# A change to a kernel

A Trainium2 kernel in raw Bass. Each change is traced through the code before it is run; then its result is given, and at the end why.

## The inputs

From the reference program:

~~~python
kernel_name = 'mk_perceiver_d1_seqx_r2_258c3a'
~~~

The reference program's inputs, by name, type and shape:

~~~text
x: float32 [16, 64, 512]
ctx_1024: float32 [16, 1601, 512]
mask_BxSxS2_ik1: int32 [16, 64, 1601]
L0_xattn_gamma: float32 [512]
L0_xattn_beta: float32 [512]
L0_attn_W_qkv: float32 [1536, 512]
L0_attn_W_out: float32 [512, 512]
L0_ffn_router_w: float32 [8, 512]
L0_ffn_expert_w1: float32 [8, 2048, 512]
L0_ffn_expert_w2: float32 [8, 512, 2048]
~~~

## The kernel

This version passes the check below. Parts that the changes do not touch are left out, as marked.

~~~python
from contextlib import ExitStack
import concourse.bass as bass
from concourse import mybir
ALU = mybir.AluOpType
ACT = mybir.ActivationFunctionType
AX = mybir.AxisListType
F32 = mybir.dt.float32
F32R = mybir.dt.float32r
I32 = mybir.dt.int32
P = 128
BATCH, SEQ, D = 16, 64, 512
T = 1601
TILES = BATCH * SEQ // P
KC = D // P
BLK = 512
CHUNKS = -(-T // P)
T_REST = T - (CHUNKS - 1) * P
NBLK = -(-T // BLK)
EXPERTS, FFN = 8, 2048
FB = FFN // BLK
FC = FFN // P
WB, WBLK = 2 * FB, KC * BLK
TOP_K = 2
TOKENS = TILES * P
SLOTS = (TOP_K * TOKENS + EXPERTS * (P - 1)) // P
ROOM = TOKENS // P + 1
PLACES = EXPERTS * ROOM
ROW = 16
WIDTHS = (288, 320, 288, 272, 256, 248, 240, 240)
MORE = 15
WIDEST = max(WIDTHS)
KINDS = WIDTHS + (P,)
LAG = 2
RING = 4
UP_BANKS = 3
TURN = 7
SCALE = float(D) ** -0.5
EPS = 1e-5
MASKED = -9000000000000000.0
LIMIT = 2.0 ** 53
HUGE = 3.0e38
GUESS = float(0x5F3759DF)
NEWTON = 3
C_ID, C_TRI, C_ONE, C_ME, C_SPARE, C_EXP = 0, P, 2 * P, 3 * P, 3 * P + 1, 3 * P + 2
C_ROOM = C_EXP + EXPERTS
C_SLOT = C_ROOM + EXPERTS
C_END = C_SLOT + SLOTS * EXPERTS
LOADED_TURNED = 3
PV_ORDER = [NBLK - 1] + list(range(NBLK - 1))
BANKS = 4
RESTS = 3
LAST = TILES - 1
def fill_order():
    for which in ("wq", "wk", "m"):
        for n in range(KC):
            yield which, 0, n
    for kind in ("xq", "rest0", "rest1", "qr"):
        yield kind, 0, 0
    for which in ("wv", "vo"):
        for n in range(KC):
            yield which, 0, n
    for kind in ("xq", "rest0", "rest1"):
        yield kind, 1, 0
    for r in range(1, TILES):
        for n in range(NBLK):
            yield "p", r - 1, n
        for kind, t in (("logit", r - 3), ("xn", r - 2), ("qr", r), ("rank", r - 3), ("g", r - 2), ("s", r - 2),
                        ("u", r - 2), ("pt", r - 2), ("out", r - 2), ("xq", r + 1), ("rest0", r + 1),
                        ("rest1", r + 1), ("xr", r - 2)):
            if 0 <= t < TILES:
                yield kind, t, 0
    for n in range(NBLK):
        yield "p", LAST, n
    for kind, t in (("logit", LAST - 2), ("xn", LAST - 1), ("rank", LAST - 2), ("g", LAST - 1), ("s", LAST - 1),
                    ("u", LAST - 1), ("pt", LAST - 1), ("xn", LAST), ("out", LAST - 1), ("g", LAST), ("s", LAST),
                    ("u", LAST), ("xr", LAST - 1), ("pt", LAST), ("logit", LAST - 1), ("out", LAST),
                    ("rank", LAST - 1), ("xr", LAST), ("logit", LAST), ("rank", LAST)):
        yield kind, t, 0
FILLS = list(fill_order())
FILL = {key: i for i, key in enumerate(FILLS)}
def by_act(kind, t, n):
    if kind == "xn":
        return t != LAST
    return n % 2 == 0 if kind in ("wq", "wk", "m") else kind not in ("out", "qr", "logit", "rank", "pt")
ACTS = [by_act(kind, t, n) for kind, t, n in FILLS]
def filled_at(kind, t, n=0):
    return FILL[kind, t, n] + 1
def copied_at(kind, t, n=0):
    i = FILL[kind, t, n]
    return ACTS[i], ACTS[:i + 1].count(ACTS[i])
def bank_at(kind, t, n=0):
    return NBLK + FILL[kind, t, n] % BANKS
def bank_before(kind, t, n=0):
    i = FILL[kind, t, n]
    return copied_at(*FILLS[i - BANKS]) if i >= BANKS else None
def scored_at(j, blk):
    return j * (NBLK - 1) + blk + 1
def summed_at(j, blk):
    return j * NBLK + PV_ORDER.index(blk) + 1
class Steps:
    def __init__(self, engine, semaphore):
        self.engine, self.semaphore, self.before, self.n = engine, semaphore, 0, 0
    def then_next(self, instruction):
        instruction.then_inc(self.semaphore, 1)
        self.n += 1
        self.engine.wait_ge(self.semaphore, self.before + self.n)
    def enter(self, turn, per_turn):
        self.start = self.before + self.n
        self.before, self.n, self.per_turn = turn * per_turn + self.start, 0, per_turn
    def leave(self, turns):
        assert self.n == self.per_turn, self.n
        self.before, self.n = self.start + turns * self.per_turn, 0
def tiles_in(width):
    return [(a, min(P, width - a)) for a in range(0, width, P)]
PER_CHUNK = [FC] * len(KINDS)
PER_BLOCK = [WB] * len(KINDS)
PER_WINDOW = [1] * len(KINDS)
PER_TILE = [len(tiles_in(width)) for width in KINDS]
PER_THIRD = [[int(len(tiles_in(width)) > t) for width in KINDS] for t in range(3)]
PER_TURNED = [2 * int(width > 2 * P) for width in KINDS]
PER_TURNED_TILE = [len(tiles_in(width)) * int(width > 2 * P) for width in KINDS]
class Window:
    def __init__(self, kind, turn=None):
        self.kind, self.turn, self.width = kind, turn, KINDS[kind]
        self.tiles = tiles_in(self.width)
        self.turned = self.width > 2 * P
        self.par, self.ring = kind % 2, kind % 4
    def at(self, per_window, k=0):
        base = sum(per_window[:self.kind]) + k
        return base if self.turn is None else self.turn * per_window[self.kind] + base
STATIC = [Window(kind) for kind in range(EXPERTS)]
def block_due(w, c):
    if c % 2:
        return None
    if c < 8:
        return w, 4 + c // 2
    return (w + 1, c // 2 - 4) if w + 1 < EXPERTS else None
def yb_of(w, t):
    return (w.at(PER_TILE, t)) % 2 if w.turn is None else 0
def adds_before(w, half):
    if w.turn is None:
        return (w.at(PER_TILE) + 1 - half) // 2
    return STATIC_ADDS[half] + (w.turn if half == 0 else 0)
STATIC_ADDS = [(sum(PER_TILE[:EXPERTS]) + 1 - half) // 2 for half in range(2)]
def turn_bank(w, t):
    return TURN if w.kind or t == 0 else UP_BANKS + t - 1
def y_bank(w, t):
    return UP_BANKS + 2 * w.par + t
def y_free(w):
    same = [v for v in STATIC[:w.kind] if not v.turned and (w.turned or v.par == w.par)]
    return same[-1].at(PER_TILE, len(same[-1].tiles)) if same else 0
def build(nc, x, ctx_in, ctx_turned, mask, gamma, beta, w_qkv, w_out, w_router, w1, w2, consts, acc):
    tokens_x = nc.dram_tensor("tokens_x", (TOKENS + P, D), F32, kind="Internal").ap()
    slots_m = nc.dram_tensor("slots_m", (PLACES * P, ROW), F32, kind="Internal").ap()
    with ExitStack() as stack:
        def sb(name, shape, dt=F32):
            return stack.enter_context(nc.sbuf_tensor(name, shape, dt))
        def sem(name):
            return stack.enter_context(nc.semaphore(name))
# ... lines 160 to 165 left out
        with nc.sbuf_tensor("arena", [P, 45704], F32) as arena:
            pass
        with (nc.sbuf_tensor("before_raw", [P, 13312], F32), nc.sbuf_tensor("w_raw_a", [P, 6, WBLK], F32) as w_raw_a,
              nc.sbuf_tensor("w_raw_b", [P, 2, WBLK], F32) as w_raw_b):
# ... lines 170 to 205 left out
        xn = arena[:, 4096:4608]
        xnT = view(4608, KC, P)
        gT = view(5120, KC, P)
        uu = arena[:, 5632:6144]
        xr = [arena[:, 6144 + i * D:6144 + (i + 1) * D] for i in range(2)]
        xrT = view(7168, KC, P)
# ... lines 212 to 239 left out
        stats, mv, rstd = small[:, 0:6], small[:, 6:8], small[:, 8:9]
        var, half = small[:, 9:10], small[:, 18:19]
        top, negtop = small[:, 10:11], small[:, 12:14]
        rowsum, inv = small[:, 14:16], small[:, 16:17]
        own_top, own_negtop = small[:, 30:31], small[:, 31:32]
        own_sum, own_inv = small[:, 32:33], small[:, 33:34]
        at = [0]
        def rt(*dims):
            n = dims[0] * (dims[1] if len(dims) == 2 else 1)
            a = route[:, at[0]:at[0] + n]
            at[0] += n
            return a.rearrange("p (a b) -> p a b", a=dims[0]) if len(dims) == 2 else a
        logit, logit2, tmp, rank = rt(EXPERTS), rt(EXPERTS), rt(EXPERTS), rt(EXPERTS)
# ... lines 253 to 257 left out
        best, low, posf, token = rt(TOP_K), rt(1), rt(TOP_K), rt(1)
        ratio = [rt(1) for _ in range(2)]
        pos = [rt(TOP_K).bitcast(I32) for _ in range(2)]
        meta = [rt(TOP_K, ROW) for _ in range(2)]
        meta_i = [m.bitcast(I32) for m in meta]
# ... lines 263 to 275 left out
        ps = stack.enter_context(nc.psum_tensor("ps", [P, 8 * BLK], F32))
        def bank(i, n=1):
            return ps[:, i * BLK:(i + n) * BLK]
# ... lines 279 to 293 left out
        exp_done = sem("exp_done")
# ... lines 295 to 301 left out
        xn_ready = sem("xn_ready")
        top_ready = sem("top_ready")
        xn2_ready = sem("xn2_ready")
        picked, ratio_ready = sem("picked"), sem("ratio_ready")
        pos_ready = sem("pos_ready")
        sent, acc_set = sem("sent"), sem("acc_set")
        count_done = sem("count_done")
        places_free = sem("places_free")
# ... lines 310 to 316 left out
        x_turned, x_high_ready, x_ready = sem("x_turned"), sem("x_high_ready"), sem("x_ready")
        up_done, gelu_done = sem("up_done"), sem("gelu_done")
        h_high_ready, h_ready = sem("h_high_ready"), sem("h_ready")
        down_done = sem("down_done")
        yT_by_act, yT_by_dve = sem("yT_by_act"), sem("yT_by_dve")
        y_turned, y_ready = sem("y_turned"), sem("y_ready")
        added = [sem(f"added{half}") for half in range(2)]
        block = stack.enter_context(nc.Block())
        def in_use(eng):
            return eng.value_load(used[0:1, :], min_val=0, max_val=MORE)
        def load_block(eng, e, j):
            w, n = (w2, j // 2) if j % 2 else (w1, j // 2)
            eng.dma_start(w_raw[j], w[bass.ds(e, 1), :, n * WBLK:(n + 1) * WBLK].rearrange("o p n -> p (o n)")
                          ).then_inc(raw_here[j], 16)
        def wait_past(eng, semaphore, value):
            if not isinstance(value, int) or value > 0:
                eng.wait_ge(semaphore, value)
        def tile_of(j):
            return res[:, j * D:(j + 1) * D]
        def runs(j):
            return 0 <= j < TILES
        def carry_waits(dve):
            dve.memset(small[:, 20:21], 0.0)
        def carry_pool_waits(pool, own, column=22):
            if not isinstance(own.before, int) or own.before + own.n >= 1:
                pool.wait_ge(own.semaphore, own.before + own.n)
            pool.tensor_tensor(small[:, column:column + 1], small[:, 21:22], small[:, 21:22], ALU.add
                               ).then_inc(own.semaphore, 1)
            own.n += 1
        def wait_copied(eng, kind, t, n=0):
            act, count = copied_at(kind, t, n)
            eng.wait_ge(copied[act], count)
        @block.sync
        def _(sp):
            def load_ctx(p, blk):
                if p == LAST:
                    sp.wait_ge(scored, scored_at(LAST, blk))
                elif p >= 1:
                    sp.wait_ge(pv_block, summed_at(p - 1, blk))
                for b in range(2):
                    sp.dma_start((ctxb_last if p == LAST else ctxb)[blk][:, b, :, :],
                                 ctx_in[2 * p + b, blk * BLK:(blk + 1) * BLK, :].rearrange("(p c) d -> p c d", p=P)
                                 ).then_inc((ctx_last_here if p == LAST else ctx_here)[blk], 16)
            def load_rest(p):
                if p >= RESTS:
                    sp.wait_ge(pv_block, summed_at(p - RESTS, NBLK - 1))
                for b in range(2):
                    sp.dma_start(rest[p % RESTS][0:T_REST, b, :], ctx_in[2 * p + b, (CHUNKS - 1) * P:T, :]
                                 ).then_inc(rest_here[p % RESTS], 16)
            def load_turned(p, blk):
                if p >= 1:
                    sp.wait_ge(scored, scored_at(p - 1, blk))
                for b in range(2):
                    sp.dma_start(ctxT[blk][:, b, :, :], ctx_turned[2 * p + b, :, LOADED_TURNED - 1 - blk, :, :]
                                 ).then_inc(ctxT_here[blk], 16)
            def load_mask(p):
                if p >= 1:
                    sp.wait_ge(bound_ready, p)
                sp.dma_start(mask_sb, mask[p * P:(p + 1) * P, :]).then_inc(mask_in, 16)
            def store_sum(t):
                act, count = copied_at("out", t)
                sp.wait_ge(copied[act], count)
                sp.dma_start(acc[t * P:(t + 1) * P, :], tile_of(t)).then_inc(acc_set, 16)
            def store_token(t):
                sp.wait_ge(xn2_ready, t + 1)
                sp.dma_start(tokens_x[t * P:(t + 1) * P, :], xr[t % 2]).then_inc(x_out[t % 2], 16)
# ... lines 383 to 448 left out
            with sp.If(more > 0):
                with sp.Fori(0, MORE) as i:
                    with sp.If(more > i):
                        w = Window(EXPERTS, i)
                        e = sp.value_load(more_e[0:1, bass.ds(i, 1)], min_val=0, max_val=EXPERTS - 1)
                        sp.wait_ge(up_done, w.at(PER_CHUNK))
                        sp.wait_ge(down_done, w.at(PER_CHUNK))
                        for j in range(WB):
                            load_block(sp, e, j)
        @block.gpsimd
        def _(pool):
            own = Steps(pool, p_own)
            def bounds(p):
                pool.wait_ge(mask_in, p * 16 + 16)
                if p >= 1:
                    wait_copied(pool, "qr", p - 1)
                carry_pool_waits(pool, own)
                pool.tensor_scalar(bound, mask_sb, 0, MASKED - LIMIT, ALU.is_equal, ALU.mult).then_inc(bound_ready, 1)
            def add_bias(j):
                pool.wait_ge(xq_ready, j + 1)
                carry_pool_waits(pool, own)
                pool.tensor_tensor(tile_of(j), tile_of(j), bet, ALU.add).then_inc(biased, 1)
            def places_kept(t):
                pool.wait_ge(sent, t * (16 * TOP_K))
                if t < TILES:
                    pool.tensor_tensor(small[:, 40 + t:41 + t], small[:, 21:22], small[:, 21:22], ALU.add
                                       ).then_inc(places_free, 1)
            def send(t):
                par = t % 2
                if t >= 1:
                    places_kept(t)
                pool.wait_ge(pos_ready, t + 1)
                carry_pool_waits(pool, own)
                for n in range(TOP_K):
                    where = bass.IndirectOffsetOnAxis(ap=pos[par][:, n:n + 1], axis=0)
# ... lines 484 to 487 left out
            for n in range(2):
                pool.memset(small[:, 24 + n:25 + n], 0.0).then_inc(places_free, 1)
            bounds(0)
            pool.wait_ge(gb_in, 32)
# ... lines 492 to 554 left out
        def _(pe):
            att_ps = bank(NBLK - 1)
            def open_fill(kind, t, n=0):
                if (prev := bank_before(kind, t, n)) is not None:
                    act, count = prev
                    pe.wait_ge(copied[act], count)
                return bank(bank_at(kind, t, n))
            def turn_weights(kind, raw, hc):
                o = open_fill(kind, 0, hc)
                for k in range(KC):
                    mm = pe.transpose(o[:, k * P:(k + 1) * P], raw[:, k, hc * P:(hc + 1) * P], ident)
                mm.then_inc(filled, 1)
            def fold(kind, left, right):
                for m in range(KC):
                    o = open_fill(kind, 0, m)
                    for hc in range(KC):
                        mm = pe.matmul(o, left[:, hc, m * P:(m + 1) * P], right[:, hc, :],
                                       start=(hc == 0), stop=(hc == KC - 1))
                    mm.then_inc(filled, 1)
            def turn_rows(kind, t, rows):
                o = open_fill(kind, t)
                for k in range(KC):
                    mm = pe.transpose(o[:, k * P:(k + 1) * P], rows[:, k * P:(k + 1) * P], ident)
                mm.then_inc(filled, 1)
            def turn_query(p):
                pe.wait_ge(xq_ready, p + 1)
                turn_rows("xq", p, xq)
            def turn_rest(p):
                pe.wait_ge(rest_here[p % RESTS], p // RESTS * 32 + 32)
                for b in range(2):
                    o = open_fill(f"rest{b}", p)
                    for k in range(KC):
                        mm = pe.transpose(o[:, k * P:k * P + T_REST], rest[p % RESTS][0:T_REST, b, k * P:(k + 1) * P],
                                          ident[0:T_REST, 0:T_REST])
                    mm.then_inc(filled, 1)
# ... lines 590 to 600 left out
            def rest_scores(p):
                wait_copied(pe, "rest1", p)
                o = open_fill("qr", p)
                for k in range(KC):
                    for b in range(2):
                        mm = pe.matmul(o[64 * b:64 * b + 64, 0:T_REST], xqT[:, k, 64 * b:64 * b + 64],
                                       ctxT_rest[:, b, k, :], start=(k == 0), stop=(k == KC - 1))
                mm.then_inc(filled, 1)
            def turn_prob(j):
                pe.wait_ge(exp_done, j + 1)
                for n, blk in enumerate(PV_ORDER):
                    o = open_fill("p", j, n)
                    for c in range(4 * blk, min(4 * blk + 4, CHUNKS)):
                        m = P if c < CHUNKS - 1 else T_REST
                        rows = prob_by_row[:, blk, c % 4, :] if blk < NBLK - 1 else prob[:, c * P:T]
                        mm = pe.transpose(o[0:m, (c % 4) * P:(c % 4 + 1) * P], rows, ident)
                    mm.then_inc(filled, 1)
# ... lines 618 to 638 left out
            def turn_first(t):
                pe.wait_ge(xn_ready, t + 1)
                turn_rows("xn", t, xn)
            def keys(t):
                wait_copied(pe, "xn", t)
                o = open_fill("g", t)
                for hc in range(KC):
                    for k in range(KC):
                        mm = pe.matmul(o[:, hc * P:(hc + 1) * P], scores_w[:, k, hc * P:(hc + 1) * P], xnT[:, k, :],
                                       start=(k == 0), stop=(k == KC - 1))
                mm.then_inc(filled, 1)
            def own_scores(t):
                wait_copied(pe, "g", t)
                o = open_fill("s", t)
                for k in range(KC):
                    mm = pe.matmul(o[:, 0:P], gT[:, k, :], xnT[:, k, :], start=(k == 0), stop=(k == KC - 1))
                mm.then_inc(filled, 1)
            def values(t):
                wait_copied(pe, "xn", t)
                o = open_fill("u", t)
                for k in range(KC):
                    mm = pe.matmul(o, xnT[:, k, :], values_w[:, k, :], start=(k == 0), stop=(k == KC - 1))
                mm.then_inc(filled, 1)
            def turn_own_probs(t):
                wait_copied(pe, "s", t)
                o = open_fill("pt", t)
                pe.transpose(o[:, 0:P], pr, ident).then_inc(filled, 1)
            def weigh(t):
                wait_copied(pe, "pt", t)
                wait_copied(pe, "u", t)
                o = open_fill("out", t)
                pe.matmul(o, prT, uu, start=True, stop=True).then_inc(filled, 1)
            def turn_second(t):
                pe.wait_ge(xn2_ready, t + 1)
                turn_rows("xr", t, xr[t % 2])
            def router(t):
                wait_copied(pe, "xr", t)
                if t == 0:
                    pe.wait_ge(rw_in, 16)
                o = open_fill("logit", t)
                for k in range(KC):
                    mm = pe.matmul(o[:, 0:EXPERTS], xrT[:, k, :], rw_sb[:, k, :], start=(k == 0), stop=(k == KC - 1))
                mm.then_inc(filled, 1)
            def ranks(t):
                par = t % 2
                pe.wait_ge(picked, t + 1)
                o = open_fill("rank", t)[:, 0:EXPERTS]
                pe.matmul(o, before_me, both[par], start=True, stop=False)
                pe.matmul(o, ones, cum[t], start=False, stop=True).then_inc(filled, 1)
# ... lines 688 to 757 left out
            keys(LAST)
            own_scores(LAST)
            values(LAST)
            turn_second(LAST - 1)
            turn_own_probs(LAST)
            router(LAST - 1)
            weigh(LAST)
            ranks(LAST - 1)
            turn_second(LAST)
            router(LAST)
            ranks(LAST)
            for kind, t, n in FILLS[-BANKS:]:
                wait_copied(pe, kind, t, n)
            pe.matmul(bank(6)[:, 0:EXPERTS], ones, cum[TILES], start=True, stop=True).then_inc(count_done, 1)
            def turn_x(w, t):
                a, m = w.tiles[t]
                pe.wait_ge(x_here[t], w.at(PER_THIRD[t], 1) * 16)
                if w.kind:
                    pe.wait_ge(x_ready, w.at(PER_TILE, t))
                o = bank(turn_bank(w, t))
                for k in range(KC):
                    mm = pe.transpose(o[:, k * P:k * P + m], xg[t][0:m, k * P:(k + 1) * P], ident[0:m, 0:m])
                mm.then_inc(x_turned, 1)
# ... lines 781 to 808 left out
            def down(w, c):
                f, q = divmod(c, 4)
                pe.wait_ge(h_ready, w.at(PER_CHUNK, c + 1))
                if q == 0:
                    pe.wait_ge(w_ready, w.at(PER_BLOCK, 2 * f + 2))
# ... lines 814 to 831 left out
                        pe.matmul(o, h_high[:, a:a + m], high[:, cols], start=first, stop=False)
                        pe.matmul(o, h_high[:, a:a + m], low[:, cols], start=False, stop=False)
                        mm = pe.matmul(o, h_low[:, a:a + m], high[:, cols], start=False, stop=final)
                mm.then_inc(down_done, 1)
            for t in range(len(STATIC[0].tiles)):
                turn_x(STATIC[0], t)
            for w in STATIC:
# ... lines 839 to 869 left out
        def _(act):
            def copy_fill(kind, t, dst, n=0, shown=None):
                act.wait_ge(filled, filled_at(kind, t, n))
                o = bank(bank_at(kind, t, n))
                act.copy(dst, shown(o) if shown else o).then_inc(copied[True], 1)
            def by_chunk(o):
                return o.rearrange("p (k t) -> p k t", k=KC)
            def copy_query(p):
                act.wait_ge(filled, filled_at("xq", p))
                act.mul(xqT, by_chunk(bank(bank_at("xq", p))), SCALE).then_inc(copied[True], 1)
            def copy_rest(p):
                for b in range(2):
                    copy_fill(f"rest{b}", p, ctxT_rest[:, b, :, :], shown=lambda o: by_chunk(o)[:, :, 0:T_REST])
            def copy_probs(j):
                for n, blk in enumerate(PV_ORDER):
                    if blk < NBLK - 1:
                        copy_fill("p", j, probT[:, 4 * blk:4 * blk + 4, :], n, lambda o: o.rearrange("p (c q) -> p c q", c=4))
                    else:
                        copy_fill("p", j, probT[0:T_REST, CHUNKS - 1, :], n, lambda o: o[0:T_REST, 0:P])
            def exps(j):
                act.wait_ge(negtop_ready, j + 1)
                nc.scalar.activation(prob, prob, ACT.Exp, bias=negtop[:, j % 2:j % 2 + 1], scale=1.0,
                                     accum_out=rowsum[:, j % 2:j % 2 + 1]).then_inc(exp_done, 1)
            def own_exps(t):
                act.wait_ge(top_ready, t + 1)
                if t == 0:
                    act.wait_ge(pr_clear, 1)
                else:
                    act.wait_ge(filled, filled_at("pt", t - 1))
                o = bank(bank_at("s", t))
                for b in range(2):
                    q = slice(64 * b, 64 * b + 64)
                    e = nc.scalar.activation(pr[q, 64 * b:64 * b + 64], o[q, 64 * b:64 * b + 64], ACT.Exp,
                                             bias=own_negtop[q, :], scale=SCALE, accum_out=own_sum[q, :])
                e.then_inc(copied[True], 1)
            def gate_exp(t):
                act.wait_ge(picked, t + 1)
                nc.scalar.activation(ratio[t % 2], ratio[t % 2], ACT.Exp).then_inc(ratio_ready, 1)
            def split_high(w, j):
                act.wait_ge(raw_here[j], w.at([1] * len(KINDS), 1) * 16)
                act.copy(w_high[j], w_raw[j]).then_inc(w_high_ready, 1)
# ... lines 911 to 942 left out
                if runs(r - 2):
                    copy_fill("xr", r - 2, xrT, shown=by_chunk)
            copy_probs(LAST)
            copy_fill("xn", LAST - 1, xnT, shown=by_chunk)
            gate_exp(LAST - 2)
            for j in range(2):
                split_high(STATIC[0], j)
            copy_fill("g", LAST - 1, gT, shown=by_chunk)
            own_exps(LAST - 1)
            copy_fill("u", LAST - 1, uu)
            act.wait_ge(pv_block, NBLK * TILES)
            copy_fill("g", LAST, gT, shown=by_chunk)
            own_exps(LAST)
            copy_fill("u", LAST, uu)
            copy_fill("xr", LAST - 1, xrT, shown=by_chunk)
            split_high(STATIC[0], 2)
            gate_exp(LAST - 1)
            copy_fill("xr", LAST, xrT, shown=by_chunk)
            split_high(STATIC[0], 3)
            gate_exp(LAST)
            def gelu(w, c):
                act.wait_ge(up_done, w.at(PER_CHUNK, c + 1))
                wait_past(act, h_ready, w.at(PER_CHUNK, c - 1))
                nc.scalar.activation(hid[:, c % 2, 0:w.width], bank(c % UP_BANKS)[:, 0:w.width], ACT.Gelu).then_inc(gelu_done, 1)
            def high_h(w, c):
                act.wait_ge(gelu_done, w.at(PER_CHUNK, c + 1))
                wait_past(act, down_done, w.at(PER_CHUNK, c - RING + 1))
                act.copy(h_ring[:, c % RING, 0, 0:w.width], hid[:, c % 2, 0:w.width]).then_inc(h_high_ready, 1)
            def high_x(w, t):
                a, m = w.tiles[t]
                act.wait_ge(x_turned, w.at(PER_TILE, t + 1))
                act.copy(xT_parts[w.par][0][:, :, a:a + m], bank(turn_bank(w, t)).rearrange("p (k t) -> p k t", k=KC)[:, :, 0:m]
                         ).then_inc(x_high_ready, 1)
            def keep_y(w):
                act.wait_ge(down_done, w.at(PER_CHUNK, FC))
                wait_past(act, y_turned, w.at(PER_TURNED_TILE))
                for d in range(2):
                    act.copy(yT[:, d, 0:w.width], bank(UP_BANKS + d)[:, 0:w.width]).then_inc(yT_by_act, 1)
# ... lines 981 to 1008 left out
        @block.vector
        def _(dve):
            own = Steps(dve, v_own)
            def rsqrt_start(v, variance):
                own.then_next(dve.tensor_scalar(v, variance, EPS, None, ALU.add))
                own.then_next(dve.tensor_scalar(rstd.bitcast(I32), v.bitcast(I32), -0.5, GUESS, ALU.mult, ALU.add))
                own.then_next(dve.tensor_scalar(v, v, -0.5, None, ALU.mult))
            def rsqrt_step(v):
                own.then_next(dve.scalar_tensor_tensor(out=half, in0=rstd, scalar=rstd, in1=v,
                                                       op0=ALU.mult, op1=ALU.mult))
                own.then_next(dve.scalar_tensor_tensor(out=rstd, in0=half, scalar=1.5, in1=rstd,
                                                       op0=ALU.add, op1=ALU.mult))
            def moments(src):
                carry_waits(dve)
                own.then_next(dve.bn_stats(stats, src))
                carry_waits(dve)
                own.then_next(dve.bn_aggr(mv, stats))
            def normalize(dst, src):
                moments(src)
                rsqrt_start(var, mv[:, 1:2])
                for _ in range(NEWTON):
                    rsqrt_step(var)
                return dve.tensor_scalar(dst, src, mv[:, 0:1], rstd, ALU.subtract, ALU.mult)
            def copy_fill(kind, n, dst):
                dve.wait_ge(filled, filled_at(kind, 0, n))
                dve.tensor_copy(dst, bank(bank_at(kind, 0, n))).then_inc(copied[False], 1)
            def queries(p):
                dve.wait_ge((x_in, x1_in, x_rest_in)[min(p, 2)], 16)
                if p >= 1:
                    dve.wait_ge(filled, filled_at("xq", p - 1))
                normalize(xq, tile_of(p)).then_inc(xq_ready, 1)
            def softmax(j):
                dve.wait_ge(bound_ready, j + 1)
                if j >= 1:
                    dve.wait_ge(filled, filled_at("p", j - 1, NBLK - 1))
                for a, b, blk in ((0, 2 * BLK, 1), (2 * BLK, 3 * BLK, 2)):
                    dve.wait_ge(scored, scored_at(j, blk))
                    dve.scalar_tensor_tensor(out=prob[:, a:b], in0=bound[:, a:b], scalar=LIMIT, in1=ps[:, a:b],
                                             op0=ALU.add, op1=ALU.min).then_inc(masked, 1)
                dve.wait_ge(filled, filled_at("qr", j))
                dve.scalar_tensor_tensor(out=prob[:, 3 * BLK:T], in0=bound[:, 3 * BLK:T], scalar=LIMIT,
                                         in1=bank(bank_at("qr", j))[:, 0:T_REST], op0=ALU.add, op1=ALU.min
                                         ).then_inc(copied[False], 1)
                dve.wait_ge(masked, j * 2 + 2)
                wait_copied(dve, "qr", j)
                own.then_next(dve.tensor_reduce(top, prob, AX.X, ALU.max))
                dve.tensor_scalar(negtop[:, j % 2:j % 2 + 1], top, -1.0, None, ALU.mult).then_inc(negtop_ready, 1)
            def attended(j):
                dve.wait_ge(pv_block, j * NBLK + NBLK)
                moments(bank(NBLK - 1))
                own.then_next(dve.reciprocal(inv, rowsum[:, j % 2:j % 2 + 1]))
                own.then_next(dve.tensor_scalar(var, mv[:, 1:2], inv, inv, ALU.mult, ALU.mult))
                rsqrt_start(var, var)
                for _ in range(NEWTON):
                    rsqrt_step(var)
                own.then_next(dve.tensor_tensor(rstd, rstd, inv, ALU.mult))
                dve.scalar_tensor_tensor(out=att, in0=bank(NBLK - 1), scalar=mv[:, 0:1], in1=gam,
                                         op0=ALU.subtract, op1=ALU.mult).then_inc(att_read, 1)
                dve.wait_ge(att_read, j + 1)
                dve.wait_ge(biased, j + 1)
                dve.scalar_tensor_tensor(out=tile_of(j), in0=att, scalar=rstd, in1=tile_of(j),
                                         op0=ALU.mult, op1=ALU.add).then_inc(res1, 1)
            def first_norm(t):
                dve.wait_ge(res1, t + 1)
                if t == 0:
                    dve.wait_ge(zero_out, 32)
                if t >= 1:
                    dve.wait_ge(filled, filled_at("xn", t - 1))
                normalize(xn, tile_of(t)).then_inc(xn_ready, 1)
            def tops(t):
                dve.wait_ge(filled, filled_at("s", t))
                o = bank(bank_at("s", t))
                for b in range(2):
                    q = slice(64 * b, 64 * b + 64)
                    own.then_next(dve.tensor_reduce(own_top[q, :], o[q, 64 * b:64 * b + 64], AX.X, ALU.max))
                dve.tensor_scalar(own_negtop, own_top, -SCALE, None, ALU.mult).then_inc(top_ready, 1)
            def copy_pt(t):
                wait_copied(dve, "s", t)
                own.then_next(dve.reciprocal(own_inv, own_sum))
                dve.wait_ge(filled, filled_at("pt", t))
                dve.tensor_copy(prT, bank(bank_at("pt", t))[:, 0:P]).then_inc(copied[False], 1)
            def second_norm(t):
                dve.wait_ge(filled, filled_at("out", t))
                dve.scalar_tensor_tensor(out=tile_of(t), in0=bank(bank_at("out", t)), scalar=own_inv,
                                         in1=tile_of(t), op0=ALU.mult, op1=ALU.add).then_inc(copied[False], 1)
                wait_copied(dve, "out", t)
                if t >= 2:
                    dve.wait_ge(filled, filled_at("xr", t - 2))
                    dve.wait_ge(x_out[t % 2], t // 2 * 16)
                normalize(xr[t % 2], tile_of(t)).then_inc(xn2_ready, 1)
            def route_first(t):
                par = t % 2
                dve.wait_ge(filled, filled_at("logit", t))
                dve.tensor_copy(logit, bank(bank_at("logit", t))[:, 0:EXPERTS]).then_inc(copied[False], 1)
                wait_copied(dve, "logit", t)
                src = logit
                for n in range(TOP_K):
                    own.then_next(dve.tensor_reduce(best[:, n:n + 1], src, AX.X, ALU.max))
                    own.then_next(dve.scalar_tensor_tensor(out=tmp, in0=src, scalar=best[:, n:n + 1], in1=expert_key,
                                                           op0=ALU.is_equal, op1=ALU.mult))
                    own.then_next(dve.tensor_reduce(low, tmp, AX.X, ALU.min))
                    own.then_next(dve.tensor_scalar(pick[par][n], tmp, low, None, ALU.is_equal))
                    if n == 0:
                        own.then_next(dve.scalar_tensor_tensor(out=logit2, in0=pick[par][0], scalar=-HUGE, in1=logit,
                                                               op0=ALU.mult, op1=ALU.add))
                        src = logit2
                own.then_next(dve.tensor_tensor(ratio[par], best[:, 1:2], best[:, 0:1], ALU.subtract))
                own.then_next(dve.tensor_tensor(both[par], pick[par][0], pick[par][1], ALU.add))
                dve.tensor_tensor(cum[t + 1], cum[t], both[par], ALU.add).then_inc(picked, 1)
            def route_second(t):
                par = t % 2
                dve.wait_ge(places_free, t + 1)
                dve.wait_ge(filled, filled_at("rank", t))
                dve.tensor_tensor(rank, bank(bank_at("rank", t))[:, 0:EXPERTS], room_row, ALU.add).then_inc(copied[False], 1)
                wait_copied(dve, "rank", t)
                own.then_next(dve.tensor_tensor(ranked, picks[par],
                                                rank.unsqueeze(1).to_broadcast([P, TOP_K, EXPERTS]), ALU.mult))
                own.then_next(dve.tensor_reduce(posf, ranked, AX.X, ALU.add))
                own.then_next(dve.tensor_copy(pos[par], posf))
                own.then_next(dve.tensor_copy(meta_i[par][:, :, 1], token.to_broadcast([P, TOP_K])))
                dve.wait_ge(ratio_ready, t + 1)
                own.then_next(dve.tensor_scalar(low, ratio[par], 1.0, None, ALU.add))
                own.then_next(dve.reciprocal(meta[par][:, 0, 0:1], low))
                own.then_next(dve.tensor_tensor(meta[par][:, 1, 0:1], ratio[par], meta[par][:, 0, 0:1], ALU.mult))
                dve.tensor_scalar(token, token, float(P), None, ALU.add).then_inc(pos_ready, 1)
                dve.wait_ge(pos_ready, t + 1)
            def split_low(w, j):
                dve.wait_ge(w_high_ready, w.at(PER_BLOCK, j + 1))
                dve.tensor_tensor(w_low[j], w_raw[j], w_high[j].bitcast(F32), ALU.subtract).then_inc(w_ready, 1)
            queries(0)
            dve.memset(zeros[:], 0.0).then_inc(zero_set, 1)
# ... lines 1140 to 1158 left out
            for r in range(1, TILES):
                if runs(r - 3):
                    route_first(r - 3)
                softmax(r)
                if runs(r - 3):
                    route_second(r - 3)
                if runs(r + 1):
                    queries(r + 1)
                if runs(r - 2):
# ... lines 1168 to 1172 left out
            route_first(LAST - 2)
            for j in range(2):
                split_low(STATIC[0], j)
            route_second(LAST - 2)
            attended(LAST)
            tops(LAST - 1)
            first_norm(LAST)
            copy_pt(LAST - 1)
            dve.wait_ge(filled, filled_at("xn", LAST))
            dve.tensor_copy(xnT, bank(bank_at("xn", LAST)).rearrange("p (k t) -> p k t", k=KC)).then_inc(copied[False], 1)
            second_norm(LAST - 1)
            tops(LAST)
            copy_pt(LAST)
            route_first(LAST - 1)
            second_norm(LAST)
            route_second(LAST - 1)
            route_first(LAST)
            route_second(LAST)
            dve.wait_ge(count_done, 1)
            own.then_next(dve.tensor_copy(count, bank(6)[:, 0:EXPERTS]))
            own.then_next(dve.scalar_tensor_tensor(out=key, in0=count, scalar=float(EXPERTS), in1=expert_key,
# ... lines 1194 to 1204 left out
            own.then_next(dve.tensor_copy(order_i, order_f))
            dve.tensor_scalar(row_i, order_f, float(ROOM * P), None, ALU.mult).then_inc(order_ready, 1)
            def count_more():
                own.then_next(dve.tensor_tensor(pairs2, pairs, count.unsqueeze(1).to_broadcast(by_pair), ALU.mult))
# ... lines 1209 to 1237 left out
            def low_h(w, c):
                dve.wait_ge(h_high_ready, w.at(PER_CHUNK, c + 1))
                dve.tensor_tensor(h_ring[:, c % RING, 1, 0:w.width], hid[:, c % 2, 0:w.width],
                                  h_ring[:, c % RING, 0, 0:w.width].bitcast(F32), ALU.subtract).then_inc(h_ready, 1)
            def low_x(w, t):
                a, m = w.tiles[t]
                dve.wait_ge(x_high_ready, w.at(PER_TILE, t + 1))
                dve.tensor_tensor(xT_parts[w.par][1][:, :, a:a + m], bank(turn_bank(w, t)).rearrange("p (k t) -> p k t", k=KC)[:, :, 0:m],
                                  xT_parts[w.par][0][:, :, a:a + m].bitcast(F32), ALU.subtract).then_inc(x_ready, 1)
            def keep_y(w):
                dve.wait_ge(down_done, w.at(PER_CHUNK, FC))
                wait_past(dve, y_turned, w.at(PER_TURNED_TILE))
                for d in range(2, KC):
                    dve.tensor_copy(yT[:, d, 0:w.width], bank(UP_BANKS + d)[:, 0:w.width]).then_inc(yT_by_dve, 1)
            def gate(w, t):
                a, m = w.tiles[t]
                if w.turned:
                    dve.wait_ge(y_turned, w.at(PER_TURNED_TILE, t + 1))
                    y = bank(TURN)[0:m, :]
                else:
                    dve.wait_ge(down_done, w.at(PER_CHUNK, FC))
                    y = bank(y_bank(w, t))[0:m, :]
                dve.wait_ge(m_here, w.at(PER_WINDOW, 1) * 16)
                if w.turn is None:
                    wait_past(dve, added[yb_of(w, t)], w.at(PER_TILE, t) // 2 * 16)
                else:
                    dve.wait_ge(added[0], adds_before(w, 0) * 16)
                dve.tensor_scalar(yb[yb_of(w, t)][0:m, :], y, ahead[w.ring][0:m, t, 0:1], None, ALU.mult).then_inc(y_ready, 1)
            for j in range(2, 4):
                split_low(STATIC[0], j)
# ... lines 1268 to 1303 left out
def kernel(x, ctx_1024, mask_BxSxS2_ik1, L0_xattn_gamma, L0_xattn_beta, L0_attn_W_qkv, L0_attn_W_out,
# ... lines 1305 to 1335 left out
    args = [nc.dram_tensor(k, v.shape, mybir.dt.from_np(v.dtype), kind="ExternalInput").ap() for k, v in a.items()]
    out = nc.dram_tensor("out_0", (TOKENS + P, D), F32, kind="ExternalOutput").ap()
# ... lines 1338 to 1341 left out
~~~

## The check

Each version is built for the chip and then run in the instruction-level simulator with its race detector on. The run must end, and the outputs must be finite and agree with the reference within bounds. A version can fail by a data race, a semaphore race, a deadlock, NaN or inf, wrong values, a read of memory that it has not written, or a refusal by the build. The simulator fills memory that was never written with NaN and refuses most reads of bytes that still belong to an earlier tile.

## Change 1, to the kernel above

~~~diff
--- before.py
+++ after.py
@@ -39,8 +39,8 @@
 MASKED = -9000000000000000.0
 LIMIT = 2.0 ** 53
 HUGE = 3.0e38
-GUESS = float(0x5F3759DF)
-NEWTON = 3
+GUESS = float(0x5F3759DF - 2 ** 31)
+ROOT_SCALE = (1024.0 / 27.0) ** 2
 C_ID, C_TRI, C_ONE, C_ME, C_SPARE, C_EXP = 0, P, 2 * P, 3 * P, 3 * P + 1, 3 * P + 2
 C_ROOM = C_EXP + EXPERTS
 C_SLOT = C_ROOM + EXPERTS
@@ -73,7 +73,7 @@
         yield "p", LAST, n
     for kind, t in (("logit", LAST - 2), ("xn", LAST - 1), ("rank", LAST - 2), ("g", LAST - 1), ("s", LAST - 1),
                     ("u", LAST - 1), ("pt", LAST - 1), ("xn", LAST), ("out", LAST - 1), ("g", LAST), ("s", LAST),
-                    ("u", LAST), ("xr", LAST - 1), ("pt", LAST), ("logit", LAST - 1), ("out", LAST),
+                    ("u", LAST), ("pt", LAST), ("xr", LAST - 1), ("out", LAST), ("logit", LAST - 1),
                     ("rank", LAST - 1), ("xr", LAST), ("logit", LAST), ("rank", LAST)):
         yield kind, t, 0
 FILLS = list(fill_order())
@@ -302,7 +302,8 @@
         xn_ready = sem("xn_ready")
         top_ready = sem("top_ready")
         xn2_ready = sem("xn2_ready")
-        picked, ratio_ready = sem("picked"), sem("ratio_ready")
+        picked, ratio_set, ratio_ready = sem("picked"), sem("ratio_set"), sem("ratio_ready")
+        gates_ready = sem("gates_ready")
         pos_ready = sem("pos_ready")
         sent, acc_set = sem("sent"), sem("acc_set")
         count_done = sem("count_done")
@@ -317,7 +318,7 @@
         x_turned, x_high_ready, x_ready = sem("x_turned"), sem("x_high_ready"), sem("x_ready")
         up_done, gelu_done = sem("up_done"), sem("gelu_done")
         h_high_ready, h_ready = sem("h_high_ready"), sem("h_ready")
-        down_done = sem("down_done")
+        down_done, first_tile_done = sem("down_done"), sem("first_tile_done")
         yT_by_act, yT_by_dve = sem("yT_by_act"), sem("yT_by_dve")
         y_turned, y_ready = sem("y_turned"), sem("y_ready")
         added = [sem(f"added{half}") for half in range(2)]
@@ -477,6 +478,7 @@
                 par = t % 2
                 if t >= 1:
                     places_kept(t)
+                pool.wait_ge(gates_ready, t + 1)
                 pool.wait_ge(pos_ready, t + 1)
                 carry_pool_waits(pool, own)
                 for n in range(TOP_K):
@@ -651,7 +653,9 @@
                 wait_copied(pe, "g", t)
                 o = open_fill("s", t)
                 for k in range(KC):
-                    mm = pe.matmul(o[:, 0:P], gT[:, k, :], xnT[:, k, :], start=(k == 0), stop=(k == KC - 1))
+                    for b in range(2):
+                        q = slice(64 * b, 64 * b + 64)
+                        mm = pe.matmul(o[q, q], gT[:, k, q], xnT[:, k, q], start=(k == 0), stop=(k == KC - 1))
                 mm.then_inc(filled, 1)
             def values(t):
                 wait_copied(pe, "xn", t)
@@ -758,10 +762,10 @@
             keys(LAST)
             own_scores(LAST)
             values(LAST)
+            turn_own_probs(LAST)
             turn_second(LAST - 1)
-            turn_own_probs(LAST)
+            weigh(LAST)
             router(LAST - 1)
-            weigh(LAST)
             ranks(LAST - 1)
             turn_second(LAST)
             router(LAST)
@@ -832,6 +836,8 @@
                         pe.matmul(o, h_high[:, a:a + m], high[:, cols], start=first, stop=False)
                         pe.matmul(o, h_high[:, a:a + m], low[:, cols], start=False, stop=False)
                         mm = pe.matmul(o, h_low[:, a:a + m], high[:, cols], start=False, stop=final)
+                        if final and w.kind == EXPERTS - 1 and t == 0:
+                            mm.then_inc(first_tile_done, 1)
                 mm.then_inc(down_done, 1)
             for t in range(len(STATIC[0].tiles)):
                 turn_x(STATIC[0], t)
@@ -903,7 +909,7 @@
                                              bias=own_negtop[q, :], scale=SCALE, accum_out=own_sum[q, :])
                 e.then_inc(copied[True], 1)
             def gate_exp(t):
-                act.wait_ge(picked, t + 1)
+                act.wait_ge(ratio_set, t + 1)
                 nc.scalar.activation(ratio[t % 2], ratio[t % 2], ACT.Exp).then_inc(ratio_ready, 1)
             def split_high(w, j):
                 act.wait_ge(raw_here[j], w.at([1] * len(KINDS), 1) * 16)
@@ -943,10 +949,10 @@
                 if runs(r - 2):
                     copy_fill("xr", r - 2, xrT, shown=by_chunk)
             copy_probs(LAST)
-            copy_fill("xn", LAST - 1, xnT, shown=by_chunk)
             gate_exp(LAST - 2)
             for j in range(2):
                 split_high(STATIC[0], j)
+            copy_fill("xn", LAST - 1, xnT, shown=by_chunk)
             copy_fill("g", LAST - 1, gT, shown=by_chunk)
             own_exps(LAST - 1)
             copy_fill("u", LAST - 1, uu)
@@ -1009,14 +1015,18 @@
         @block.vector
         def _(dve):
             own = Steps(dve, v_own)
-            def rsqrt_start(v, variance):
-                own.then_next(dve.tensor_scalar(v, variance, EPS, None, ALU.add))
-                own.then_next(dve.tensor_scalar(rstd.bitcast(I32), v.bitcast(I32), -0.5, GUESS, ALU.mult, ALU.add))
-                own.then_next(dve.tensor_scalar(v, v, -0.5, None, ALU.mult))
-            def rsqrt_step(v):
-                own.then_next(dve.scalar_tensor_tensor(out=half, in0=rstd, scalar=rstd, in1=v,
+            def rsqrt(variance):
+                own.then_next(dve.tensor_scalar(var, variance, EPS, ROOT_SCALE, ALU.add, ALU.mult))
+                own.then_next(dve.tensor_scalar(rstd.bitcast(I32), var.bitcast(I32), -0.5, GUESS, ALU.mult, ALU.add))
+                own.then_next(dve.scalar_tensor_tensor(out=half, in0=rstd, scalar=rstd, in1=var,
                                                        op0=ALU.mult, op1=ALU.mult))
-                own.then_next(dve.scalar_tensor_tensor(out=rstd, in0=half, scalar=1.5, in1=rstd,
+                own.then_next(dve.scalar_tensor_tensor(out=half, in0=half, scalar=-10.0 / 3.0, in1=half,
+                                                       op0=ALU.add, op1=ALU.mult))
+                own.then_next(dve.scalar_tensor_tensor(out=rstd, in0=half, scalar=5.0, in1=rstd,
+                                                       op0=ALU.add, op1=ALU.mult))
+                own.then_next(dve.scalar_tensor_tensor(out=half, in0=rstd, scalar=rstd, in1=var,
+                                                       op0=ALU.mult, op1=ALU.mult))
+                own.then_next(dve.scalar_tensor_tensor(out=rstd, in0=half, scalar=-64.0 / 3.0, in1=rstd,
                                                        op0=ALU.add, op1=ALU.mult))
             def moments(src):
                 carry_waits(dve)
@@ -1025,9 +1035,7 @@
                 own.then_next(dve.bn_aggr(mv, stats))
             def normalize(dst, src):
                 moments(src)
-                rsqrt_start(var, mv[:, 1:2])
-                for _ in range(NEWTON):
-                    rsqrt_step(var)
+                rsqrt(mv[:, 1:2])
                 return dve.tensor_scalar(dst, src, mv[:, 0:1], rstd, ALU.subtract, ALU.mult)
             def copy_fill(kind, n, dst):
                 dve.wait_ge(filled, filled_at(kind, 0, n))
@@ -1054,13 +1062,12 @@
                 own.then_next(dve.tensor_reduce(top, prob, AX.X, ALU.max))
                 dve.tensor_scalar(negtop[:, j % 2:j % 2 + 1], top, -1.0, None, ALU.mult).then_inc(negtop_ready, 1)
             def attended(j):
+                dve.wait_ge(exp_done, j + 1)
+                own.then_next(dve.reciprocal(inv, rowsum[:, j % 2:j % 2 + 1]))
                 dve.wait_ge(pv_block, j * NBLK + NBLK)
                 moments(bank(NBLK - 1))
-                own.then_next(dve.reciprocal(inv, rowsum[:, j % 2:j % 2 + 1]))
                 own.then_next(dve.tensor_scalar(var, mv[:, 1:2], inv, inv, ALU.mult, ALU.mult))
-                rsqrt_start(var, var)
-                for _ in range(NEWTON):
-                    rsqrt_step(var)
+                rsqrt(var)
                 own.then_next(dve.tensor_tensor(rstd, rstd, inv, ALU.mult))
                 dve.scalar_tensor_tensor(out=att, in0=bank(NBLK - 1), scalar=mv[:, 0:1], in1=gam,
                                          op0=ALU.subtract, op1=ALU.mult).then_inc(att_read, 1)
@@ -1104,6 +1111,8 @@
                 src = logit
                 for n in range(TOP_K):
                     own.then_next(dve.tensor_reduce(best[:, n:n + 1], src, AX.X, ALU.max))
+                    if n == 1:
+                        dve.tensor_tensor(ratio[par], best[:, 1:2], best[:, 0:1], ALU.subtract).then_inc(ratio_set, 1)
                     own.then_next(dve.scalar_tensor_tensor(out=tmp, in0=src, scalar=best[:, n:n + 1], in1=expert_key,
                                                            op0=ALU.is_equal, op1=ALU.mult))
                     own.then_next(dve.tensor_reduce(low, tmp, AX.X, ALU.min))
@@ -1112,26 +1121,26 @@
                         own.then_next(dve.scalar_tensor_tensor(out=logit2, in0=pick[par][0], scalar=-HUGE, in1=logit,
                                                                op0=ALU.mult, op1=ALU.add))
                         src = logit2
-                own.then_next(dve.tensor_tensor(ratio[par], best[:, 1:2], best[:, 0:1], ALU.subtract))
                 own.then_next(dve.tensor_tensor(both[par], pick[par][0], pick[par][1], ALU.add))
                 dve.tensor_tensor(cum[t + 1], cum[t], both[par], ALU.add).then_inc(picked, 1)
+            def gates(t):
+                par = t % 2
+                dve.wait_ge(places_free, t + 1)
+                own.then_next(dve.tensor_copy(meta_i[par][:, :, 1], token.to_broadcast([P, TOP_K])))
+                own.then_next(dve.tensor_scalar(token, token, float(P), None, ALU.add))
+                dve.wait_ge(ratio_ready, t + 1)
+                own.then_next(dve.tensor_scalar(low, ratio[par], 1.0, None, ALU.add))
+                own.then_next(dve.reciprocal(meta[par][:, 0, 0:1], low))
+                dve.tensor_tensor(meta[par][:, 1, 0:1], ratio[par], meta[par][:, 0, 0:1], ALU.mult).then_inc(gates_ready, 1)
             def route_second(t):
                 par = t % 2
-                dve.wait_ge(places_free, t + 1)
                 dve.wait_ge(filled, filled_at("rank", t))
                 dve.tensor_tensor(rank, bank(bank_at("rank", t))[:, 0:EXPERTS], room_row, ALU.add).then_inc(copied[False], 1)
                 wait_copied(dve, "rank", t)
                 own.then_next(dve.tensor_tensor(ranked, picks[par],
                                                 rank.unsqueeze(1).to_broadcast([P, TOP_K, EXPERTS]), ALU.mult))
                 own.then_next(dve.tensor_reduce(posf, ranked, AX.X, ALU.add))
-                own.then_next(dve.tensor_copy(pos[par], posf))
-                own.then_next(dve.tensor_copy(meta_i[par][:, :, 1], token.to_broadcast([P, TOP_K])))
-                dve.wait_ge(ratio_ready, t + 1)
-                own.then_next(dve.tensor_scalar(low, ratio[par], 1.0, None, ALU.add))
-                own.then_next(dve.reciprocal(meta[par][:, 0, 0:1], low))
-                own.then_next(dve.tensor_tensor(meta[par][:, 1, 0:1], ratio[par], meta[par][:, 0, 0:1], ALU.mult))
-                dve.tensor_scalar(token, token, float(P), None, ALU.add).then_inc(pos_ready, 1)
-                dve.wait_ge(pos_ready, t + 1)
+                dve.tensor_copy(pos[par], posf).then_inc(pos_ready, 1)
             def split_low(w, j):
                 dve.wait_ge(w_high_ready, w.at(PER_BLOCK, j + 1))
                 dve.tensor_tensor(w_low[j], w_raw[j], w_high[j].bitcast(F32), ALU.subtract).then_inc(w_ready, 1)
@@ -1161,6 +1170,7 @@
                     route_first(r - 3)
                 softmax(r)
                 if runs(r - 3):
+                    gates(r - 3)
                     route_second(r - 3)
                 if runs(r + 1):
                     queries(r + 1)
@@ -1173,6 +1183,7 @@
             route_first(LAST - 2)
             for j in range(2):
                 split_low(STATIC[0], j)
+            gates(LAST - 2)
             route_second(LAST - 2)
             attended(LAST)
             tops(LAST - 1)
@@ -1185,8 +1196,10 @@
             copy_pt(LAST)
             route_first(LAST - 1)
             second_norm(LAST)
+            gates(LAST - 1)
             route_second(LAST - 1)
             route_first(LAST)
+            gates(LAST)
             route_second(LAST)
             dve.wait_ge(count_done, 1)
             own.then_next(dve.tensor_copy(count, bank(6)[:, 0:EXPERTS]))
@@ -1255,7 +1268,10 @@
                     dve.wait_ge(y_turned, w.at(PER_TURNED_TILE, t + 1))
                     y = bank(TURN)[0:m, :]
                 else:
-                    dve.wait_ge(down_done, w.at(PER_CHUNK, FC))
+                    if w.kind == EXPERTS - 1 and t == 0:
+                        dve.wait_ge(first_tile_done, 1)
+                    else:
+                        dve.wait_ge(down_done, w.at(PER_CHUNK, FC))
                     y = bank(y_bank(w, t))[0:m, :]
                 dve.wait_ge(m_here, w.at(PER_WINDOW, 1) * 16)
                 if w.turn is None:
~~~

### Trace

1. The diff, in order.
- `GUESS` drops by 2^31; `NEWTON` goes; `ROOT_SCALE` arrives.
- `fill_order` tail: `pt`, `xr`, `out`, `logit` replaces `xr`, `pt`, `logit`, `out`. This drives banks 4 to 7 and the `filled`/`copied` counts.
- New semaphores: `ratio_set`, `gates_ready`, `first_tile_done`.
- Pool `send` also waits for `gates_ready`.
- `own_scores` computes only two 64x64 diagonal blocks.
- PE tail: `turn_own_probs(LAST)` before `turn_second(LAST - 1)`, `weigh(LAST)` before `router(LAST - 1)`.
- `down` increments `first_tile_done`; `gate` waits for it.
- ACT: `gate_exp` waits for `ratio_set`; `copy_fill("xn", LAST - 1)` moves behind two `split_high`.
- DVE: new `rsqrt`; `inv` computed early in `attended`; `ratio` earlier in `route_first`; `gates(t)` split from `route_second`; calls to `gates` added.

2. Does `rsqrt` still yield 1/sqrt(var+EPS)? The integer result is (0x5F3759DF - bits/2) - 2^31, whose bit pattern is the usual guess with the sign bit set, so rstd = -y. With u = y²·var, half becomes u² - (10/3)u, and rstd = -(u² - (10/3)u + 5)y = -(8/3)y1, a third-order step. Then half = (64/9)u1, and (half - 64/3)·rstd = (512/27)(3 - u1)y1 = (1024/27)·y1(3 - u1)/2. The variance was multiplied by (1024/27)², so the root carries 27/1024 and the factors cancel. A starting error of 3.4% falls to about 1e-4, then about 1e-8. Every step goes through `own.then_next`. The values hold.

3. Is `attended` safe with `inv` first? `dve.wait_ge(exp_done, j + 1)` covers the accumulator `rowsum[:, j % 2]`. The last reader of `inv` in the preceding `attended` also ended with `own.then_next`. `rsqrt(var)` works on `var` in place in its first step. Closed.

4. Does `own_scores` leave anything unread-safe? `tops` and `own_exps` read only `o[q, 64 * b:64 * b + 64]` for both b, which are the written blocks. The blocks lie on partitions 0-63 and 64-127, different quadrants; the Trainium skill's PSUM page gives the zero region per bank and quadrant, so interleaving the two groups does not clear one with the other.

5. `ratio`, first trip: `best[:, 1:2]` has been waited for through `own` before the subtraction reads it. ACT waits for `ratio_set >= 1`, writes exp in place, and `gates(0)` waits for `ratio_ready >= 1`. The same slot is next written at t = 2, after `gates(0)` has run. Nothing stale is read.

6. Removed waits: `places_free` moved from `route_second` to `gates`, which every printed call places in front of `route_second`, so `pos[par]` is still guarded on the same queue. The removed `dve.wait_ge(pos_ready, t + 1)` protected `token`; its update is now an `own.then_next`. Pool needs both `gates_ready` and `pos_ready` before sending, covering `meta` and `pos`.

7. Now the fill order. `copied_at` gives `ACTS[i], ACTS[:i + 1].count(ACTS[i])`: a fill's count is its rank in `FILLS` among the fills copied by the same engine. So each engine must execute its copies in `FILLS` order. TILES = 16·64/128 = 8, LAST = 7. The new tail is p7 (four), logit5, xn6, rank5, g6, s6, u6, pt6, xn7, out6, g7, s7, u7, pt7, xr6, out7, logit6, rank6, xr7, logit7, rank7.

8. ACT's part behind the four p7: xn6, g6, s6, u6, g7, s7, u7, xr6, xr7. Its code copies xn, g, `own_exps`, u for LAST-1, then g, `own_exps`, u for LAST, then xr6, xr7. It agrees.

9. PE's part: `turn_own_probs(LAST)`, `turn_second(LAST - 1)`, `weigh(LAST)`, `router(LAST - 1)`, `ranks(LAST - 1)` gives pt7, xr6, out7, logit6, rank6. It agrees with the new list.

10. DVE's part by the list: logit5, rank5, pt6, xn7, out6, pt7, out7, logit6, rank6, logit7, rank7. `by_act` returns False for out, logit, rank and pt, and for xn at LAST. Its code after the change is `copy_pt(LAST)`, `route_first(LAST - 1)`, `second_norm(LAST)`, `gates(LAST - 1)`, `route_second(LAST - 1)`. So DVE copies logit6 before out7, against the list. The old list had logit6 before out7, which matched.

11. What do the counts do? DVE's fills number 6 (odd n of wq, wk, m) + 8 each of qr, logit, rank, pt, out + xn7 = 47. From the end: rank7 is 47, logit7 46, rank6 45, logit6 44, out7 43, pt7 42. After `copy_pt(LAST)` the semaphore `copied[False]` stands at 42.

12. `route_first(6)` then waits for `filled` at logit6. PE can deliver it: out7 comes first, needing pt7 and u7 copied, and `router(6)` needs xr6 copied by ACT. The `tensor_copy` into `logit` increments `copied[False]` to 43. The next line, `wait_copied(dve, "logit", t)`, asks for `copied[False] >= 44`.

13. Can another increment supply the 44th? `copied[False]` is raised only by DVE copies; ACT raises `copied[True]`. The remaining DVE copy is in `second_norm(7)`, with `copied[False]` on out7, which stands behind this wait on the same queue. DVE therefore waits for an instruction it has not issued. The run of calls from `route_first(LAST - 2)` to `count_done` is fully visible, so no unseen line puts out7 earlier.

14. Does PE run into it too? rank6 needs `picked >= 7`, which comes at the end of `route_first(6)` and never happens. ACT's `gate_exp(6)` needs `ratio_set >= 7`, also behind the blocked wait. All three engines stop.

15. Remaining places. `gate_exp(5)` and the two `split_high` now stand ahead of xn6; the gating of those weight loads is left out, so no finding rests there. `first_tile_done` is incremented once, on the final matmul of tile 0 of window 7; width 240 gives tiles of 128 and 112, so the later `down_done` increment belongs to another matmul, as far as the printed part of `down` shows.

16. Weighing: the arithmetic, the split of `gates` and the diagonal scores hold on the printed lines. The reordered fill list against the unchanged `route_first(LAST - 1)` / `second_norm(LAST)` order makes DVE wait for 44 while it can reach only 43, on every schedule. No earlier race was found. The forecast is a hang in the tail of the routing phase.

Verdict before the run: it deadlocks (chance of passing: 3 in 100).

### Result

The version deadlocked.

~~~text
DeadlockException: Deadlock detected!
simulate(): machine quiescent with 29 timeline(s) still parked — deadlock:
  core 0 I-2728: parked on SemWait { wait: SyncWait { sync_type: semaphore, id: 145, ant_name: Some("picked"), wait_mode: sem_ge_imm, wait_value: Some(7), wait_reg: None }, receive_overhead_ns: 12 }
  core 0 I-281: parked on SemWait { wait: SyncWait { sync_type: semaphore, id: 144, ant_name: Some("xn2_ready"), wait_mode: sem_ge_imm, wait_value: Some(8), wait_reg: None }, receive_overhead_ns: 0 }
  core 0 I-6618: parked on SemWait { wait: SyncWait { sync_type: semaphore, id: 146, ant_name: Some("ratio_set"), wait_mode: sem_ge_imm, wait_value: Some(7), wait_reg: None }, receive_overhead_ns: 8 }
[cut]
~~~

## Trying a fix

Steps 10 to 13 found DVE's wait for 44 on `copied[False]`: `picked` parked at 7, `ratio_set` at 7 and `xn2_ready` at 8 all wait behind it. DVE must copy out7 before logit6, as the new list and PE do. The rest of the message is cut.

~~~diff
--- before.py
+++ after.py
@@ -1195,6 +1195,6 @@
             tops(LAST)
             copy_pt(LAST)
+            second_norm(LAST)
             route_first(LAST - 1)
-            second_norm(LAST)
             gates(LAST - 1)
             route_second(LAST - 1)
~~~

DVE now copies pt7, out7, logit6, rank6, so out7 raises `copied[False]` to 43 and logit6 to 44. PE can fill out7 without `picked` at 7, so no new circle shows. `second_norm(LAST)` still waits for `x_out[1]` at 48, whose stores stand partly in left-out SP code. `first_tile_done` and the expert windows come after the old hang and are untested, the main remaining risk. Chance of passing: 87 in 100.

The patched version passed the check.

The run confirms that `second_norm(LAST)` ahead of `route_first(LAST - 1)` ends the hang and that the rest of change 1 passes; the patched version was not run on a chip. The patch cures the fault and keeps the whole change. It puts `route_first(LAST - 1)` behind `second_norm(LAST)`. It gives up no routing of tile 6 during the fill of out7, since PE in change 1 already fills out7 ahead of logit6. Putting logit6 before out7 in `fill_order` and on PE would also match, but takes back part of the reordering.

## Why change 1 failed

`copied_at` makes a fill's count its rank in `FILLS` among the copies of one engine. The rule, from the code, is that each engine must execute its copies in `FILLS` order for the count to stand for that fill. Before change 1 the list had logit6 ahead of out7, which matched DVE's calls.

A chip would hang too (not run): the wait is in the program and no other engine raises that semaphore.

The trace in hindsight. The forecast was right. Steps 10 to 13 decided it.

Step 13 is false in "The remaining DVE copy is in `second_norm(7)`": four copies remain, out7, rank6, logit7 and rank7. All stand behind the blocked wait, so its conclusion stays.

Step 14 did not name the wait for `xn2_ready` at 8. It follows as well, since `second_norm(7)` never runs; the parked instruction is likely `store_token(LAST)`.

Step 15 rested partly on left-out lines, in `down` and in the gating of weight loads. The patched version passed with both places as change 1 left them.

To carry over. When a list that defines semaphore counts by rank is reordered, write out each engine's copies in program order and compare them with the list. If an engine waits for a count that it cannot reach without one of its own copies behind that wait, and no other engine raises the semaphore, the wait can never end. A wait on another engine can still end, but its count may then be reached before the copy it was meant for.
